# A change to a kernel

A Trainium2 kernel in raw Bass. Each change is traced through the code before it is run; then its result is given, and at the end why.

## The inputs

From the reference program:

~~~python
kernel_name = 'mk_sandwich_d2_jaxref_r8_ad9cd8'
~~~

The reference program's inputs, by name, type and shape:

~~~text
L0_attn_x: float32 [1, 2048, 128]
L0_attn_W_qkv: float32 [128, 384]
L0_attn_b_qkv: float32 [384]
L0_attn_W_proj: float32 [128, 128]
L0_attn_b_proj: float32 [128]
L0_ffn_wi: float32 [512, 128]
L0_ffn_bi: float32 [512]
L0_ffn_wo: float32 [128, 512]
L0_ffn_bo: float32 [128]
L0_ffn_lora_A: float32 [8, 16, 128]
L0_ffn_lora_B: float32 [8, 512, 16]
L0_ffn_gate_w: float32 [8, 128]
L0_ffn_gate_b: float32 [8]
L1_attn_Wq: float32 [128, 1024]
L1_attn_Wkv: float32 [128, 2048]
L1_attn_Wo: float32 [1024, 128]
L1_attn_bo: float32 [128]
L1_attn_pre_proj: float32 [16, 16]
L1_attn_post_proj: float32 [16, 16]
L1_attn_mem_k: float32 [16, 16, 64]
L1_attn_mem_v: float32 [16, 16, 64]
L1_ffn_ln_w: float32 [128]
L1_ffn_ln_b: float32 [128]
L1_ffn_router_w: float32 [128, 8]
L1_ffn_gate_w: float32 [8, 128, 256]
L1_ffn_up_w: float32 [8, 128, 256]
L1_ffn_down_w: float32 [8, 256, 128]
L1_ffn_sh_gate: float32 [128, 256]
L1_ffn_sh_up: float32 [128, 256]
L1_ffn_sh_down: float32 [256, 128]
~~~

## The kernel

This version passes the check below. Parts that the changes do not touch are left out, as marked.

~~~python
from contextlib import ExitStack
import concourse.bass as bass
from concourse import mybir
ALU = mybir.AluOpType
ACT = mybir.ActivationFunctionType
AX = mybir.AxisListType
F32 = mybir.dt.float32
P = 128
TOK = 2048
NT = TOK // P
E0 = 8
FF = 512
H1, DH, MEM, TOPK = 16, 64, 16, 64
INNER = H1 * DH
UNITS = NT * H1
WIDE = MEM + TOK
FI = 256
EPS = 1e-5
LOW = 2.0 ** -30
FILL = -1.0
NS = 3
SC = 1024
BIG_ = 2.0 ** 90
RANGE = 60000.0
NEAR = 2.0 ** -11
SLACK = 2.0 ** -14
CH = 16
HALF = 2.0 ** 23
CUT = 56
CONSTS = 4 + 2 * E0 + 9
GU = 4
NG = UNITS // GU
F16 = mybir.dt.float16
BF16 = mybir.dt.bfloat16
_INS = ['L0_attn_x', 'L0_attn_W_qkv', 'L0_attn_b_qkv', 'L0_ffn_wi', 'L0_ffn_bi', 'L0_ffn_wo', 'L0_ffn_bo',
# ... lines 36 to 39 left out
def wide(t):
    return MEM + P * (t + 1)
def slots(t):
    return -(-P * (t + 1) // SC)
def lists(row, n, c):
    k = n // 64 + (4 * c < n % 64)
    return bass.AP(tensor=row.tensor, offset=row.offset + 4 * c, ap=[list(row.ap[0]), [64, k], [1, 4]])
class Fills:
    def __init__(self):
        self.names, self.engine = [], []
    def add(self, name, engine):
        self.names.append(name)
        self.engine.append(engine)
    def index(self, name):
        return self.names.index(name)
    def drained(self, n):
        return self.engine[:n + 1].count(self.engine[n])
# ... lines 57 to 95 left out
def plan_slots():
    names = [("q", 0, 0, 0)]
    for k in range(NG):
        names.append(("m", k, 0, 0))
        for i in range(GU):
            if i == GU - 1 and k + 1 < NG:
                names.append(("q", k + 1, 0, 0))
            names += [("s", k, i, c) for c in range(slots(k // 4))]
    return names
def plan_turns():
    names = []
    for k in range(NG):
        names += [("p", k, j) for j in range(k // 4 + 1)]
        names.append(("m", k, 0))
    return names
# ... lines 111 to 117 left out
    def up(n):
        for i in range(2):
            f.add(("g", *divmod(n, 4), i), "act")
            f.add(("u", *divmod(n, 4), i), "dve")
# ... lines 122 to 127 left out
def build(nc, out, x, Wqkv, bqkv, wi, bi, wo, bo0, loraA, loraB, gate_w, gate_b, Wq, Wkv, Wo, bo1, pre, mem_k, mem_v,
          ln_w, ln_b, router_w, gw1, uw1, dw1, shg, shu, shd):
    fills, ffills = plan_fills(), plan_ffn1()
    with ExitStack() as ctx:
        def sb(name, shape, dt=F32):
            return ctx.enter_context(nc.sbuf_tensor(name, shape, dt))
        def sem(name):
            return ctx.enter_context(nc.semaphore(name))
        X = sb("X", [P, NT, P])
        Y = sb("Y", [P, NT, P])
        hT = sb("hT", [P, TOK])
        R = sb("R", [P, (NS * GU + 2) * WIDE])
        WP = sb("WP", [P, 4096])
        G = sb("G", [P, H1, P])
        Mk = sb("Mk", [P, H1 * MEM])
        qT = sb("qT", [P, 2, GU, P])
        M = sb("M", [P, H1, P])
        MV = sb("MV", [2 * GU * MEM, 2, 512])
        Zs = sb("Zs", [P, 512])
# ... lines 147 to 150 left out
        r9 = sb("r9", [P, GU, 9])
        hit = sb("hit", [P, GU, 9])
        place = sb("place", [P, 9])
# ... lines 154 to 158 left out
        cnt = sb("cnt", [P, 2, GU])
        idx = sb("idx", [P, GU])
# ... lines 161 to 166 left out
        rden = sb("rden", [P, GU])
        bob = sb("bob", [P, P])
# ... lines 169 to 186 left out
        SA = R[:, 0:16512]
        BIG = R[:, 16512:16512 + 12288]
        w0 = WP[:, :]
        PT = WP[:, 0:2048].rearrange("p (r c) -> p r c", r=4)
        ACC = WP[:, 2048:4096].rearrange("p (t c) -> p t c", t=NT)
# ... lines 192 to 217 left out
        mk_r = SA[0:MEM, 8192:9216]
        Wv_r = SA[:, 9216:10240]
        pre_b = SA[:, 10240:10368].rearrange("p (c k) -> p c k", c=8)
        WqT = SA[:, 4096:5120].rearrange("p (c n) -> p c n", c=8)
        WkT = SA[:, 5120:6144].rearrange("p (c n) -> p c n", c=8)
        mkT = SA[:, 10368:10496].rearrange("p (c m) -> p c m", c=8)
        mv_r = SA[0:MEM, 10496:11520]
        WvT = SA[:, 11520:12544].rearrange("p (c n) -> p c n", c=8)
        mvT = SA[:, 12544:12672].rearrange("p (c m) -> p c m", c=8)
        WvZ = SA[:, 13184:15232].rearrange("p (c e n) -> p c e n", c=8, e=2)
        mvZ = SA[:, 15232:16256].rearrange("p (c e m) -> p c e m", c=8, e=2)
        mkS = SA[:, 2048:4096].rearrange("p (c k m) -> p c k m", c=8, k=H1)
        S = R[:, 0:NS * GU * WIDE].rearrange("p (r i n) -> p r i n", r=NS, i=GU)
        A = R[:, NS * GU * WIDE:(NS * GU + 2) * WIDE].rearrange("p (r n) -> p r n", r=2)
        F = sb("F", [P, GU, WIDE], BF16)
        gw_sb = SA[:, 0:2304].rearrange("p (e i) -> p e i", e=E0 + 1)
        uw_sb = SA[:, 2304:4608].rearrange("p (e i) -> p e i", e=E0 + 1)
        dw_sb = SA[:, 4608:6912].rearrange("p (e i d) -> p e i d", e=E0 + 1, i=2)
        N1 = SA[:, 6912:8960].rearrange("p (t c) -> p t c", t=NT)
        xsT = SA[:, 11008:13056]
        lnw = SA[:, 13056:13312].rearrange("p (a c) -> p a c", a=2)
        sg = BIG[:, 0:2048].rearrange("p (r c) -> p r c", r=4)
        hm = BIG[:, 2048:6144].rearrange("p (r i c) -> p r i c", r=4, i=2)
        XS = BIG[:, 6144:8192].rearrange("p (t c) -> p t c", t=NT)
        WkS = BIG[:, 4096:4096 + 8192].rearrange("p (r c k n) -> p r c k n", r=2, c=8, k=4)
        banks = [ctx.enter_context(nc.psum_tensor(f"bank{n}", [P, 2, 512] if n < 4 and n % 2 == 0 else [P, 512], F32))
                 for n in (0, 2, 4, 5, 6, 7)]
        bank = [banks[0][:, 0, :], banks[0][:, 1, :], banks[1][:, 0, :], banks[1][:, 1, :],
                banks[2][:, :], banks[3][:, :], banks[4][:, :], banks[5][:, :]]
        score = [banks[0][:, :, :].rearrange("p a b -> p (a b)"), banks[1][:, :, :].rearrange("p a b -> p (a b)")]
        s_x, s_w0, s_stage, s_wa, s_wf, s_ln = (sem(n) for n in ("s_x", "s_w0", "s_stage", "s_wa", "s_wf", "s_ln"))
        s_const = sem("s_const")
        s_dve = sem("s_dve")
# ... lines 251 to 264 left out
        s_out = sem("s_out")
        s_wv, s_ones = sem("s_wv"), sem("s_ones")
        s_sfill, s_sdrain = sem("s_sfill"), sem("s_sdrain")
        s_cut = sem("s_cut")
        s_cnt = sem("s_cnt")
        s_eight = sem("s_eight")
        s_lose = sem("s_lose")
        s_prob = sem("s_prob")
        s_pm = sem("s_pm")
        s_tfill, s_tdrain = sem("s_tfill"), sem("s_tdrain")
        s_pv = sem("s_pv")
        s_zs = sem("s_zs")
        s_yb, s_acc = sem("s_yb"), sem("s_acc")
        s_y1 = sem("s_y1")
        s_sig_in, s_sig = sem("s_sig_in"), sem("s_sig")
        s_ffill, s_fdrain_a, s_fdrain_v = (sem(n) for n in ("s_ffill", "s_fdrain_a", "s_fdrain_v"))
        slot_of = {name: n for n, name in enumerate(plan_slots())}
        turn_of = {name: n for n, name in enumerate(plan_turns())}
        def last_slot(k, i):
            return slot_of["s", k, i, slots(k // 4) - 1]
        def turned(k):
            return turn_of["p", k, k // 4] + 1
        def half(k):
            return slice(GU * MEM * (k % 2), GU * MEM * (k % 2) + GU * MEM)
        def blocks_before(k):
            return sum(j // 4 + 1 for j in range(k))
        block = ctx.enter_context(nc.Block())
        @block.sync
        def _(sp):
            sp.dma_start(X[:, :, :], x[0].rearrange("(t p) c -> p t c", p=P)).then_inc(s_x, 16)
            sp.dma_start(Wqkv_sb, Wqkv).then_inc(s_w0, 16)
            sp.dma_start(wi_r, wi.rearrange("(f p) c -> p f c", p=P)).then_inc(s_stage, 16)
            sp.dma_start(wo_r, wo).then_inc(s_stage, 16)
            for f in range(4):
                sp.dma_start(lB_r[:, f], loraB[:, f * P:(f + 1) * P, :].rearrange("e f r -> f e r")).then_inc(s_stage, 16)
            sp.dma_start(lA_r, loraA.rearrange("e r c -> (e r) c")).then_inc(s_stage, 16)
            sp.dma_start(gw_r, gate_w).then_inc(s_stage, 16)
            sp.wait_ge(s_tfill, turned(NG - 1))
            sp.wait_ge(s_pm, NG)
            sp.dma_start(lnw[:, 0, :], ln_w.rearrange("(a n) -> a n", a=1).to_broadcast([P, P])).then_inc(s_ln, 16)
            sp.dma_start(lnw[:, 1, :], ln_b.rearrange("(a n) -> a n", a=1).to_broadcast([P, P])).then_inc(s_ln, 16)
            sp.dma_start(gw_sb[:, 0:E0, :], gw1.rearrange("e c i -> c e i")).then_inc(s_wf, 16)
            sp.dma_start(uw_sb[:, 0:E0, :], uw1.rearrange("e c i -> c e i")).then_inc(s_wf, 16)
            sp.dma_start(dw_sb[:, 0:E0], dw1.rearrange("e (i p) d -> p e i d", p=P)).then_inc(s_wf, 16)
            sp.dma_start(gw_sb[:, E0, :], shg).then_inc(s_wf, 16)
            sp.dma_start(uw_sb[:, E0, :], shu).then_inc(s_wf, 16)
            sp.dma_start(dw_sb[:, E0], shd.rearrange("(i p) d -> p i d", p=P)).then_inc(s_wf, 16)
            sp.wait_ge(s_y1, 1)
            sp.dma_start(out[0].rearrange("(t p) c -> p t c", p=P), X[:, :, :]).then_inc(s_out, 16)
            sp.wait_ge(s_out, 16)
        @block.gpsimd
        def _(pool):
            pool.memset(ident[:, :], 0.0).then_inc(s_pool, 1)
            pool.memset(cmask[:, :], 0.0).then_inc(s_pool, 1)
            pool.memset(bdm[:, :], 1.0).then_inc(s_pool, 1)
            pool.memset(onerow[:, :], 1.0).then_inc(s_const, 1)
            pool.memset(tworow[:, :], 2.0).then_inc(s_const, 1)
            pool.memset(kvr[:, :, 256:257], 1.0).then_inc(s_const, 1)
            pool.memset(ownb[:, :, :], 1.0).then_inc(s_pool, 1)
            pool.memset(hot[:, :, :], 0.0).then_inc(s_pool, 1)
            pool.memset(full[:, 0:1], 1.0).then_inc(s_pool, 1)
            pool.memset(full[:, 1:2], 0.0).then_inc(s_pool, 1)
            pool.memset(place[:, 0:1], 0.0).then_inc(s_const, 1)
            for n in range(E0):
                pool.memset(rank8[:, :, n:n + 1], float(E0 - n)).then_inc(s_const, 1)
                pool.memset(place[:, n + 1:n + 2], float(n + 1)).then_inc(s_const, 1)
            pool.wait_ge(s_pool, 7)
            pool.affine_select(out=ident[:, :], in_=ident[:, :], compare_op=ALU.not_equal, fill=1.0, base=0,
                               pattern=[[-1, P]], channel_multiplier=1).then_inc(s_const, 1)
            pool.affine_select(out=cmask, in_=cmask, compare_op=ALU.is_ge, fill=FILL, base=0,
                               pattern=[[-1, P]], channel_multiplier=1).then_inc(s_pool, 1)
            b3 = bdm[:, :].rearrange("p (b m) -> p b m", b=16)
            pool.affine_select(out=b3, in_=b3, compare_op=ALU.is_ge, fill=0.0, base=0,
                               pattern=[[-8, 16], [0, 8]], channel_multiplier=1).then_inc(s_pool, 1)
            pool.affine_select(out=ownb[:, :, :], in_=ownb[:, :, :], compare_op=ALU.is_ge, fill=0.0, base=0,
                               pattern=[[-GU * MEM, 2], [-MEM, GU]], channel_multiplier=1).then_inc(s_pool, 1)
            pool.memset(hot[:, :, P - 1:P], 1.0).then_inc(s_const, 1)
            for n, fill in ((0, 0.0), (1, FILL / 2)):
                pool.affine_select(out=full[:, n:n + 1], in_=full[:, n:n + 1], compare_op=ALU.is_ge, fill=fill,
                                   base=MEM + 1 - TOPK, pattern=[[0, 1]], channel_multiplier=1).then_inc(s_const, 1)
            pool.wait_ge(s_pool, 10)
            pool.wait_ge(s_const, 4 + 2 * E0 + 4)
            pool.affine_select(out=b3, in_=b3, compare_op=ALU.is_ge, fill=0.0, base=7,
                               pattern=[[8, 16], [0, 8]], channel_multiplier=-1).then_inc(s_const, 1)
            pool.affine_select(out=ownb[:, :, :], in_=ownb[:, :, :], compare_op=ALU.is_ge, fill=0.0, base=MEM - 1,
                               pattern=[[GU * MEM, 2], [MEM, GU]], channel_multiplier=-1).then_inc(s_const, 1)
            pool.tensor_copy(cmaskb[:, :], cmask).then_inc(s_const, 1)
            pool.tensor_copy(identb[:, :], ident[:, :]).then_inc(s_const, 1)
            pool.tensor_scalar(nidentb[:, :], ident[:, :], -1.0, None, ALU.mult).then_inc(s_const, 1)
        @block.scalar
        def _(act):
            acts = [0]
            def link(ins):
                acts[0] += 1
                ins.then_inc(s_act, 1)
                act.wait_ge(s_act, acts[0])
            def drain(name, dst, func=ACT.Copy, src=lambda b: b, **kw):
                n = fills.index(name)
                act.wait_ge(s_fill, n + 1)
                act.activation(dst, src(bank[n % 8]), func, **kw).then_inc(s_drain_a, 1)
            def sqrt(n):
                act.wait_ge(s_var, n)
                act.activation(std[:, :], mv[:, :, 1], ACT.Sqrt).then_inc(s_std, 1)
# ... lines 368 to 377 left out
            act.dma_start(mv_r.rearrange("m (h d) -> m h d", h=H1), mem_v.rearrange("h m d -> m h d")).then_inc(s_wa, 16)
            act.dma_start(bob[:, :], bo1.rearrange("(a n) -> a n", a=1).to_broadcast([P, P])).then_inc(s_wa, 16)
            act.dma_start(mk_r.rearrange("m (h d) -> m h d", h=H1), mem_k.rearrange("h m d -> m h d")).then_inc(s_wa, 16)
            act.dma_start(Wo_sb, Wo.rearrange("(c p) n -> p c n", p=P)).then_inc(s_wa, 16)
            for j in range(2):
                act.dma_start(pre_b[DH * j:DH * (j + 1)],
                              pre.rearrange("(c j) k -> j c k", j=2)[j:j + 1].to_broadcast([DH, 8, H1])).then_inc(s_wa, 16)
            sqrt(1)
            for b in range(4):
# ... lines 387 to 398 left out
            act.activation(lAT, bank[n % 8][:, 0:P], ACT.Copy)
            act.activation(gwT[:, :], bank[n % 8][:, P:P + E0], ACT.Copy).then_inc(s_drain_a, 1)
            sqrt(3)
            for b in range(4):
# ... lines 403 to 426 left out
            for g in range(4):
                drain(("MV", g), MV[half(g), g // 2, :], src=lambda k: k[0:GU * MEM, :])
            act.wait_ge(s_drain_a, fills.engine.count("act"))
            act.wait_ge(s_const, CONSTS)
            for g in range(2):
                act.activation(MV[half(g), :, :].rearrange("p g (i c) -> p g i c", c=P)[:, :, :, P - 1],
                               ownb[half(g), g, :].unsqueeze(1).to_broadcast([GU * MEM, 2, GU]), ACT.Copy)\
                    .then_inc(s_ones, 1)
            def drain_slot(name):
                kind, k, i, c = name
                n = slot_of[name]
                src = score[n % 2]
                act.wait_ge(s_sfill, n + 1)
                if kind == "q":
                    act.activation(qT[:, k % 2].rearrange("p h n -> p (h n)"), src[:, 0:GU * P], ACT.Copy)\
                        .then_inc(s_sdrain, 1)
                elif kind == "m":
                    if k >= NS:
                        act.wait_ge(s_tfill, turned(k - NS))
                        act.wait_ge(s_pm, k - NS + 1)
                    act.activation(S[:, k % NS, :, 0:MEM], src[:, 0:GU * MEM].rearrange("p (i m) -> p i m", i=GU), ACT.Copy)\
                        .then_inc(s_sdrain, 1)
                else:
                    w = min(SC, P * (k // 4 + 1) - SC * c)
                    act.activation(S[:, k % NS, i, MEM + SC * c:MEM + SC * c + w], src[:, 0:w], ACT.Copy)\
                        .then_inc(s_sdrain, 1)
            def slots_of(k):
                return [name for name in plan_slots()
                        if name[1] == k and name[0] != "q" or name[0] == "q" and name[1] == k + 1]
            def late_from(k):
                return 1 + 2 * slots(k // 4)
            def drain_early(k):
                for name in slots_of(k)[:late_from(k)]:
                    drain_slot(name)
            def drain_late(k, first, last=None):
                if k < NG:
                    for name in slots_of(k)[late_from(k):][first:last]:
                        drain_slot(name)
            def count_above(k, i):
                u = GU * k + i
                n = wide(k // 4)
                if u:
                    act.wait_ge(s_cnt, u)
                act.wait_ge(s_cut, k + 1)
                act.activation(A[:, 0, 0:n], S[:, k % NS, i, 0:n], ACT.Sign, bias=cutb[:, k % 2, i:i + 1], scale=BIG_,
                               accum_out=cnt[:, k % 2, i:i + 1]).then_inc(s_cnt, 1)
            def exponent(k, i):
                n = wide(k // 4)
                act.wait_ge(s_lose, k + 1)
                row = S[:, k % NS, i, 0:n]
                act.activation(row, row, ACT.Exp, bias=negm[:, k % 2, i:i + 1], scale=1.0 / LOW).then_inc(s_prob, 1)
            def drain_turn(k, j):
                n, b = turn_of["p", k, j], blocks_before(k) + j
                act.wait_ge(s_tfill, n + 1)
                if b >= 4:
                    act.wait_ge(s_pv, b - 3)
                act.activation(PT[:, b % 4, :], bank[4 + n % 2], ACT.Relu).then_inc(s_tdrain, 1)
            def drain_rest(k):
                n = turn_of["m", k, 0]
                act.wait_ge(s_tfill, n + 1)
                if k:
                    act.wait_ge(s_yb, k)
                act.activation(PmT[half(k), :], bank[4 + n % 2][0:GU * MEM, 0:P], ACT.Copy).then_inc(s_tdrain, 1)
                act.wait_ge(s_pv, blocks_before(k + 1))
                act.activation(Zs[:, :], bank[6], ACT.Copy).then_inc(s_zs, 1)
            drain_slot(("q", 0, 0, 0))
            drain_early(0)
            drain_late(0, 0)
            drain_early(1)
            for p in range(NG + 1):
                turns = list(range((p - 1) // 4 + 1)) if p >= 1 else []
                if p >= 1:
                    for i in range(GU):
                        exponent(p - 1, i)
                        drain_late(p + 1, i, i + 1)
                    drain_late(p + 1, GU)
                    for j in turns[0:3]:
                        drain_turn(p - 1, j)
                else:
                    drain_late(1, 0)
                if p < NG:
                    for i in range(GU):
                        count_above(p, i)
                        for j in turns[3 + i:4 + i]:
                            drain_turn(p - 1, j)
                if p >= 1:
                    for j in turns[7 if p < NG else 3:]:
                        drain_turn(p - 1, j)
                    drain_rest(p - 1)
                if p + 2 < NG:
                    drain_early(p + 2)
            def fdrain(name, dst, func=ACT.Copy, **kw):
                n = ffills.index(name)
                act.wait_ge(s_ffill, n + 1)
                act.activation(dst, bank[n % 8], func, **kw).then_inc(s_fdrain_a, 1)
            sqrt(6)
            sqrt(7)
            sqrt(8)
            for b in range(4):
                fdrain(("xf", b), hT[:, 512 * b:512 * b + 512])
            act.wait_ge(s_sig_in, 1)
            act.activation(sm[:, 5, :], sm[:, 4, :], ACT.Sigmoid).then_inc(s_sig, 1)
            for b in range(4):
                fdrain(("xs", b), xsT[:, 512 * b:512 * b + 512])
            for e in range(E0 + 1):
                for b in range(4):
                    for i in range(2):
                        k = (e * 4 + b) * 2 + i
                        if k >= 4:
                            m = (k - 4) // 2
                            act.wait_ge(s_fdrain_v, ffills.drained(ffills.index(("u", *divmod(m, 4), k % 2))))
                        fdrain(("g", e, b, i), sg[:, k % 4, :], ACT.Silu)
            sqrt(9)
        @block.tensor
        def _(pe):
            def open_fill(name):
                n = fills.index(name)
                if n >= 8:
                    m = n - 8
                    pe.wait_ge(s_drain_a if fills.engine[m] == "act" else s_drain_v, fills.drained(m))
                return bank[n % 8]
            def turn_rows(which, count, src):
                pe.wait_ge(s_rows, count)
                for b in range(4):
                    k = open_fill((which[0], which[1], b))
                    for i in range(4):
                        last = pe.transpose(k[:, P * i:P * i + P], src[:, 4 * b + i, :], ident[:, :])
                    last.then_inc(s_fill, 1)
# ... lines 555 to 618 left out
            def mids(b):
                for n in range(8):
                    k = open_fill(("mid", b, n))
                    f = n % 4
                    pe.matmul(k, wiT[:, P * f:P * f + P], hT[:, 512 * b:512 * b + 512], start=True, stop=False)
                    pe.matmul(k, lBT[:, P * f:P * f + P], pickT[:, n // 4, 512 * b:512 * b + 512], start=False, stop=True)\
                        .then_inc(s_fill, 1)
# ... lines 626 to 675 left out
            for g in range(4):
# ... lines 677 to 680 left out
                last.then_inc(s_fill, 1)
            pe.wait_ge(s_drain_a, fills.engine.count("act"))
            pe.wait_ge(s_drain_v, fills.engine.count("dve"))
            pe.wait_ge(s_ones, 3)
            def open_slot(name):
                n = slot_of[name]
                if n >= 2:
                    pe.wait_ge(s_sdrain, n - 1)
                return score[n % 2]
            def queries(k):
                t, g = divmod(k, 4)
                to = open_slot(("q", k, 0, 0))
                for i in range(GU):
                    last = pe.matmul(to[:, P * i:P * i + P], G[:, GU * g + i, :], hT[:, P * t:P * t + P], start=True, stop=True)
                last.then_inc(s_sfill, 1)
            def memories(k):
                t, g = divmod(k, 4)
                to = open_slot(("m", k, 0, 0))
                pe.matmul(to[:, 0:GU * MEM], hT[:, P * t:P * t + P], Mk[:, GU * MEM * g:GU * MEM * g + GU * MEM], start=True,
                          stop=True).then_inc(s_sfill, 1)
# ... lines 701 to 728 left out
            def turn_memory(k):
                n = turn_of["m", k, 0]
                pe.wait_ge(s_tdrain, n - 1)
                pe.wait_ge(s_pm, k + 1)
                pe.transpose(bank[4 + n % 2][0:GU * MEM, 0:P], Pm[:, :, :].rearrange("p i m -> p (i m)"), ident[:, :])\
                    .then_inc(s_tfill, 1)
            def product(k, j):
                pe.wait_ge(s_tdrain, turn_of["p", k, j] + 1)
                if j == 0 and k:
                    pe.wait_ge(s_zs, k)
                pe.matmul(bank[6], Y[:, j, :], PT[:, (blocks_before(k) + j) % 4, :], start=(j == 0), stop=(j == k // 4))\
                    .then_inc(s_pv, 1)
            def values(k):
                t = k // 4
                turn(k, 0)
                for j in range(t + 1):
                    if j < t:
                        turn(k, j + 1)
                    else:
                        turn_memory(k)
                    product(k, j)
            def outputs(k):
                g = k % 4
                pe.wait_ge(s_tdrain, turn_of["m", k, 0] + 1)
                if k:
                    pe.wait_ge(s_acc, k)
                pe.matmul(bank[7], PmT[half(k), :], MV[half(k), g // 2, :], start=True, stop=False, skip_group_check=True)
                pe.wait_ge(s_zs, k + 1)
                for i in range(GU):
                    last = pe.matmul(bank[7][:, P * i:P * i + P], Zs[:, P * i:P * i + P], M[:, GU * g + i, :], start=False,
                                     stop=True, skip_group_check=True)
                last.then_inc(s_yb, 1)
            def group_scores(k):
                memories(k)
                scores(k, 0)
                scores(k, 1)
                scores(k, 2)
                if k + 1 < NG:
                    queries(k + 1)
                scores(k, 3)
# ... lines 769 to 778 left out
            def open_ffill(name):
                n = ffills.index(name)
                if n >= 8:
                    m = n - 8
                    pe.wait_ge(s_fdrain_a if ffills.engine[m] == "act" else s_fdrain_v, ffills.drained(m))
                return bank[n % 8]
            pe.wait_ge(s_rows, 4)
# ... lines 786 to 804 left out
            def up(n):
                e, b = divmod(n, 4)
                src = (xsT if e < E0 else hT[:, :])[:, 512 * b:512 * b + 512]
                for i in range(2):
                    for kind, w in (("g", gw_sb), ("u", uw_sb)):
                        k = open_ffill((kind, e, b, i))
                        pe.matmul(k, w[:, e, P * i:P * i + P], src, start=True, stop=True).then_inc(s_ffill, 1)
            def down(n):
                e, b = divmod(n, 4)
                pe.wait_ge(s_fdrain_v, ffills.drained(ffills.index(("u", e, b, 1))))
                k = open_ffill(("d", e, b))
                for i in range(4):
                    for c in range(2):
                        last = pe.matmul(k[:, P * i:P * i + P], hm[:, n % 4, c, P * i:P * i + P], dw_sb[:, e, c, :],
                                         start=(c == 0), stop=(c == 1))
                last.then_inc(s_ffill, 1)
# ... lines 821 to 826 left out
        def _(dve):
            done = [0]
            def mark(ins):
                done[0] += 1
                ins.then_inc(s_dve, 1)
            def link(ins):
                mark(ins)
                dve.wait_ge(s_dve, done[0])
            norms = [0]
            def normalize(src, dst):
                norms[0] += 1
                for t in range(NT):
                    mark(dve.bn_stats(st6[:, t, :], src[:, t, :]))
                dve.wait_ge(s_dve, done[0])
                for t in range(NT):
                    mark(dve.bn_aggr(mv[:, t, :], st6[:, t, :]))
                dve.wait_ge(s_dve, done[0])
                dve.tensor_scalar(mv[:, :, 1], mv[:, :, 1], EPS, None, ALU.add).then_inc(s_var, 1)
                dve.wait_ge(s_std, norms[0])
                link(dve.reciprocal(rstd[:, :], std[:, :]))
                for t in range(NT):
                    mark(dve.tensor_scalar(dst[:, t, :], src[:, t, :], mv[:, t, 0:1], rstd[:, t:t + 1],
                                           ALU.subtract, ALU.mult))
                dve.wait_ge(s_dve, done[0])
            def drained(name):
                n = fills.index(name)
                dve.wait_ge(s_fill, n + 1)
                return bank[n % 8]
            def bc(ap, n):
                return ap.unsqueeze(len(ap.shape)).to_broadcast(list(ap.shape) + [n])
            T1r = T1.rearrange("p (t c) -> p t c", t=NT)
# ... lines 858 to 876 left out
            dve.wait_ge(s_drain_v, 5)
            dve.wait_ge(s_dve, done[0])
            dve.tensor_scalar(kvm[:, P:P + 16], bdm[:, :].rearrange("p (b m) -> p b m", b=16)[:, :, 0], ksum, None,
                              ALU.mult).then_inc(s_kvm, 1)
            for b in range(8):
                k = drained(("att", b)).rearrange("p (t c) -> p t c", t=2)
# ... lines 883 to 897 left out
            link(dve.tensor_reduce(sm[:, 0, :], L, AX.X, ALU.max))
            dve.tensor_tensor(L, L, bc(sm[:, 0, :], E0), ALU.subtract).then_inc(s_logit, 1)
            dve.wait_ge(s_exp, 1)
            link(dve.tensor_reduce(sm[:, 1, :], L, AX.X, ALU.add))
            dve.wait_ge(s_const, CONSTS)
            def first_max(values, best, onehot):
                link(dve.tensor_reduce(best, values, AX.X, ALU.max))
                link(dve.tensor_tensor(tmp, values, bc(best, E0), ALU.is_equal))
                link(dve.tensor_tensor(tmp, tmp, rank8[:, :, :], ALU.mult))
                link(dve.tensor_reduce(sm[:, 7, :], tmp, AX.X, ALU.max))
                link(dve.tensor_tensor(onehot, tmp, bc(sm[:, 7, :], E0), ALU.is_equal))
# ... lines 909 to 914 left out
            for n in range(2):
                for b in range(4):
# ... lines 917 to 919 left out
                    if n == 1:
                        ins.then_inc(s_drain_v, 1)
                    else:
                        mark(ins)
                dve.wait_ge(s_dve, done[0])
                if n:
                    dve.wait_ge(s_drain_v, fills.drained(fills.index(("lowrank", 3))))
                dve.sem_inc(s_pick, 1)
            for b in range(4):
                k = drained(("ffn0", b))
                for i in range(4):
                    t = 4 * b + i
                    ins = dve.tensor_scalar(Y[:, t, :], k[:, P * i:P * i + P], sm[:, 2, t:t + 1], None, ALU.mult)
                    if i < 3:
                        mark(ins)
                ins.then_inc(s_drain_v, 1)
                if b == 1:
                    dve.wait_ge(s_wa, 16 * 9)
                    link(dve.tensor_scalar(pre_b, pre_b, DH ** -0.5 * LOW, None, ALU.mult))
            dve.wait_ge(s_dve, done[0])
            dve.wait_ge(s_drain_v, fills.drained(fills.index(("ffn0", 3))))
            dve.wait_ge(s_drain_a, fills.drained(fills.index("memk")))
            dve.tensor_tensor(mkS, mkT.unsqueeze(2).to_broadcast([P, 8, H1, MEM]), bc(pre_b, MEM), ALU.mult)\
                .then_inc(s_mkS, 1)
            for g in range(4):
                if g >= 2:
                    dve.wait_ge(s_fill, fills.index(("G", g - 2)) + 1)
                for c in range(8):
                    ins = dve.tensor_tensor(WkS[:, g % 2, c], WkT[:, c, :].unsqueeze(1).to_broadcast([P, 4, P]),
                                            bc(pre_b[:, c, 4 * g:4 * g + 4], P), ALU.mult)
                    if c < 7:
                        mark(ins)
                ins.then_inc(s_WkS, 1)
            dve.wait_ge(s_drain_a, fills.drained(fills.index("memv")))
            mark(dve.tensor_copy(sm[:, 4, 0:8], WvT[:, :, P - 1]))
# ... lines 955 to 958 left out
            for e in range(2):
                own = slice(DH * e, DH * e + DH)
                mark(dve.tensor_tensor(WvZ[own, :, e, :], WvT[own], bc(sm[own, 4, 0:8], P), ALU.subtract))
                for j in range(2):
                    m0 = MEM * (2 * j + e)
                    mark(dve.tensor_copy(mvZ[own, j::2, e, m0:m0 + MEM], mvT[own, j::2, :]))
            mark(dve.tensor_tensor(Wo_sb, Wo_sb, bc(sm[:, 5, 0:8], P), ALU.subtract))
            link(dve.tensor_scalar(bob[:, :], bob[:, :], sm[:, 6, 0:1], None, ALU.subtract))
            dve.sem_inc(s_wv, 1)
            dve.wait_ge(s_WkS, 4)
            dve.wait_ge(s_mkS, 1)
            normalize(Y, T1r)
            link(dve.tensor_tensor(X[:, :, :], X[:, :, :], T1r, ALU.add))
            normalize(X, Y)
            dve.sem_inc(s_rows, 1)
            dve.wait_ge(s_fill, fills.index(("h", 2, 3)) + 1)
            dve.memset(Y[:, :, P - 1:P], 1.0).then_inc(s_ones, 1)
            dve.wait_ge(s_fill, fills.index(("MV", 3)) + 1)
            link(dve.memset(ACC[:, :, P - 1:P], 0.0))
            link(dve.memset(doubts[:, :, :], 0.0))
            def list_step(k, first, count):
                if k >= NG:
                    return
                n = wide(k // 4)
                for m in range(first, first + count):
                    i, c = divmod(m, CH)
                    if c == 0:
                        dve.wait_ge(s_sdrain, last_slot(k, i) + 1)
                    mark(dve.max(cand[:, :, c, i], lists(S[:, k % NS, i, 0:n], n, c)))
            def pivots(k):
                def beside(step, ins):
                    mark(ins)
                    stage = done[0]
                    list_step(k + 1, 4 * step, 4)
                    dve.wait_ge(s_dve, stage)
                    return step + 1
                dve.wait_ge(s_dve, done[0])
                mark(dve.tensor_reduce(top[:, :], cand[:, 0].rearrange("p l u -> p u l"), AX.X, ALU.max))
                link(dve.tensor_scalar(W16[:, 0, :], cand[:, :, :, :].rearrange("p r l u -> p (r l u)"), 1.0 / LOW, -RANGE,
                                       ALU.mult, ALU.max))
                flip, runs, step = 0, 8, 0
                while runs < TOPK:
                    inner = 8 * CH * GU // (2 * runs)
                    src = W16[:, flip, :].rearrange("p (r h n) -> p r h n", r=runs, h=2)
                    flip = 1 - flip
                    dst = W16[:, flip, :].rearrange("p (h r n) -> p h r n", h=2, r=runs)
                    mark(dve.tensor_tensor(dst[:, 0], src[:, :, 0, :], src[:, ::-1, 1, :], ALU.max))
                    step = beside(step, dve.tensor_tensor(dst[:, 1], src[:, :, 0, :], src[:, ::-1, 1, :], ALU.min))
                    d = runs // 2
                    while d:
                        src = W16[:, flip, :].rearrange("p (r h n) -> p r h n", h=2, n=d * inner)
                        flip = 1 - flip
                        dst = W16[:, flip, :].rearrange("p (r h n) -> p r h n", h=2, n=d * inner)
                        mark(dve.tensor_tensor(dst[:, :, 0, :], src[:, :, 0, :], src[:, :, 1, :], ALU.max))
                        step = beside(step, dve.tensor_tensor(dst[:, :, 1, :], src[:, :, 0, :], src[:, :, 1, :], ALU.min))
                        d //= 2
                    runs *= 2
                src = W16[:, flip, :].rearrange("p (r h u) -> p r h u", h=2, u=GU)
                dst = W16[:, 1 - flip, 0:CUT * GU].rearrange("p (r u) -> p r u", u=GU)
                beside(step, dve.tensor_tensor(dst, src[:, 0:CUT, 0, :], src[:, CUT - 1::-1, 1, :], ALU.max))
                link(dve.tensor_reduce(piv[:, :], dst.rearrange("p r u -> p u r"), AX.X, ALU.min))
                mark(dve.tensor_scalar(negm[:, k % 2, :], top[:, :], -1.0 / LOW, None, ALU.mult))
                link(dve.tensor_scalar(cutt[:, :], piv[:, :], -BIG_ * LOW * (1 - NEAR), BIG_ * LOW * SLACK,
                                       ALU.mult, ALU.add))
                link(dve.scalar_tensor_tensor(out=cutb[:, k % 2, :], in0=piv[:, :], scalar=-BIG_ * LOW * (1 + NEAR),
                                              in1=cutt[:, :], op0=ALU.mult, op1=ALU.max))
                dve.sem_inc(s_cut, 1)
            def below(k, i):
                u, n = GU * k + i, wide(k // 4)
                row = S[:, k % NS, i, 0:n]
                if i == 0:
                    link(dve.tensor_scalar(r9[:, :, 0], cutb[:, k % 2, :], -1.0 / BIG_, None, ALU.mult))
                link(dve.scalar_tensor_tensor(out=A[:, 1, 0:n], in0=row, scalar=r9[:, i, 0:1], in1=row, op0=ALU.is_gt,
                                              op1=ALU.subtract, reverse1=True))
                dve.max(r9[:, i, 1:9], A[:, 1, 0:n]).then_inc(s_eight, 1)
                dve.wait_ge(s_eight, u + 1)
            def gather_step(k, n):
                if k < 0:
                    return dve.memset(rden[:, :], 1.0)
                if n == 0:
                    dve.wait_ge(s_yb, k + 1)
                    return dve.reciprocal(rden[:, :], bank[7].rearrange("p (i c) -> p i c", i=GU)[:, :, P - 1])
                t, g, i = k // 4, k % 4, n - 1
                y = ACC[:, t, 0:P - 1]
                return dve.scalar_tensor_tensor(out=y, in0=bank[7][:, P * i:P * i + P - 1], scalar=rden[:, i:i + 1],
                                                in1=bob[:, 0:P - 1] if g == 0 and i == 0 else y, op0=ALU.mult,
                                                op1=ALU.add)
            def mask(k, i):
                n = wide(k // 4)
                mark(dve.tensor_scalar(F[:, i, 0:n], S[:, k % NS, i, 0:n], thr[:, i:i + 1], 4.0, ALU.is_lt, ALU.mult))
            def settle(k):
                n = wide(k // 4)
                rest, eight = A[:, 1, 0:n], r9[:, 0, 1:9]
                dve.drain()
                dve.tensor_reduce(doubts[:, 0, 0:GU], doubt[:, :].rearrange("p (g i) -> p i g", i=GU), AX.X, ALU.max)
                dve.drain()
                dve.transpose(doubts[:, 1, :], doubts[:, 0, :])
                dve.drain()
                dve.tensor_reduce(doubts[:, 0, 0:1], doubts[:, 1, :], AX.X, ALU.max)
                dve.drain()
                dve.transpose(doubts[:, 1, :], doubts[:, 0, :])
# ... lines 1060 to 1062 left out
                with dve.Fori(0, GU) as i:
                    row = R[:, bass.ds(i * WIDE + (k % NS) * GU * WIDE, n)]
                    with dve.If(dve.value_load(flag[0:1, bass.ds(i + 1, 1)], min_val=0, max_val=1) != 0):
# ... lines 1066 to 1072 left out
                        dve.max(eight, rest)
                        dve.drain()
                        dve.tensor_copy(thr[:, bass.ds(i, 1)], eight[:, 7:8])
                        dve.tensor_scalar(F[:, :, :].rearrange("p i n -> p (i n)")[:, bass.ds(i * WIDE, n)], row, eight[:, 7:8],
                                          4.0, ALU.is_lt, ALU.mult)
                        dve.drain()
            def threshold(k):
                t = k // 4
                n = wide(t)
                th = thr[:, :]
                dve.wait_ge(s_cnt, GU * k + GU)
                dve.wait_ge(s_eight, GU * k + GU)
                mark(dve.tensor_scalar(idx[:, :], cnt[:, k % 2, :], -0.5, TOPK - n / 2 + 0.25, ALU.mult, ALU.add))
                mark(dve.scalar_tensor_tensor(out=tie[:, :], in0=r9[:, :, 1], scalar=-BIG_, in1=cutb[:, k % 2, :],
                                              op0=ALU.mult, op1=ALU.is_le))
                link(gather_step(k - 2, 0))
                mark(dve.tensor_scalar(idx[:, :], idx[:, :], HALF, -HALF, ALU.add, ALU.add))
                link(gather_step(k - 2, 1))
                mark(dve.tensor_tensor(hit[:, :, :], place[:, :].unsqueeze(1).to_broadcast([P, GU, 9]), bc(idx[:, :], 9),
                                       ALU.is_equal))
                link(gather_step(k - 2, 2))
                mark(dve.tensor_tensor(hit[:, :, :], hit[:, :, :], r9[:, :, :], ALU.mult))
                link(gather_step(k - 2, 3))
                mark(dve.tensor_reduce(th, hit[:, :, :], AX.X, ALU.add))
                last = gather_step(k - 2, 4)
                if k >= 2:
                    last.then_inc(s_acc, 1)
                    dve.wait_ge(s_acc, k - 1)
                dve.wait_ge(s_dve, done[0])
                if t == 0:
                    link(dve.tensor_scalar(th, th, full[:, 0:1], full[:, 1:2], ALU.mult, ALU.add))
                for g in range(4):
                    rows_g = slice(32 * g, 32 * g + 32)
                    mark(dve.scalar_tensor_tensor(out=doubt[:, GU * g:GU * g + GU], in0=th[rows_g, :], scalar=0.0,
                                                  in1=tie[rows_g, :], op0=ALU.is_equal, op1=ALU.max))
                judged = done[0]
                if k:
                    dve.wait_ge(s_tfill, turned(k - 1))
                mask(k, 0)
                dve.wait_ge(s_dve, judged)
                mark(dve.tensor_reduce(doubts[:, 0, 0:1], doubt[:, :], AX.X, ALU.max))
                judged = done[0]
                mask(k, 1)
                dve.wait_ge(s_dve, judged)
                mark(dve.transpose(doubts[:, 1, :], doubts[:, 0, :]))
                judged = done[0]
                mask(k, 2)
                dve.wait_ge(s_dve, judged)
                mark(dve.tensor_reduce(flag[:, 0:1], doubts[0:1, 1, :], AX.X, ALU.max))
                judged = done[0]
                mask(k, 3)
                dve.wait_ge(s_dve, judged)
                doubtful = dve.value_load(flag[0:1, 0:1], min_val=0, max_val=1)
                with dve.If(doubtful != 0):
                    settle(k)
                dve.wait_ge(s_dve, done[0])
                dve.sem_inc(s_lose, 1)
            def memory_weights(k):
                dve.wait_ge(s_prob, GU * k + GU)
                if k:
                    dve.wait_ge(s_tfill, turn_of["m", k - 1, 0] + 1)
                dve.scalar_tensor_tensor(out=Pm[:, :, :], in0=F[:, :, 0:MEM], scalar=1.0, in1=S[:, k % NS, :, 0:MEM],
                                         op0=ALU.is_lt, op1=ALU.mult).then_inc(s_pm, 1)
            list_step(0, 0, CH * GU)
            for p in range(NG):
                pivots(p)
                if p >= 1:
                    memory_weights(p - 1)
                for i in range(GU):
                    below(p, i)
                threshold(p)
            memory_weights(NG - 1)
            for k in (NG - 2, NG - 1):
                for n in range(5):
                    link(gather_step(k, n))
                dve.sem_inc(s_acc, 1)
            normalize(ACC, N1)
            link(dve.tensor_tensor(X[:, :, :], X[:, :, :], N1, ALU.add))
            normalize(X, Y)
            normalize(Y, N1)
            dve.wait_ge(s_ln, 48)
            link(dve.tensor_tensor(N1, N1, lnw[:, 0, :].unsqueeze(1).to_broadcast([P, NT, P]), ALU.mult))
            dve.tensor_tensor(N1, N1, lnw[:, 1, :].unsqueeze(1).to_broadcast([P, NT, P]), ALU.add).then_inc(s_rows, 1)
            n = ffills.index("logit1")
            dve.wait_ge(s_ffill, n + 1)
            dve.tensor_copy(L.rearrange("p t e -> p (t e)"), bank[n % 8][:, 0:NT * E0]).then_inc(s_fdrain_v, 1)
            dve.wait_ge(s_fdrain_v, 1)
            first_max(L, sm[:, 4, :], oh1)
            dve.sem_inc(s_sig_in, 1)
            dve.wait_ge(s_sig, 1)
            dve.tensor_tensor(XS, N1, bc(sm[:, 5, :], P), ALU.mult).then_inc(s_rows, 1)
            def ff(name):
                n = ffills.index(name)
                dve.wait_ge(s_ffill, n + 1)
                return bank[n % 8]
            def hidden(n):
                e, b = divmod(n, 4)
                if n >= 4:
                    dve.wait_ge(s_ffill, ffills.index(("d", *divmod(n - 4, 4))) + 1)
                for i in range(2):
                    dve.wait_ge(s_fdrain_a, ffills.drained(ffills.index(("g", e, b, i))))
                    dve.tensor_tensor(hm[:, n % 4, i, :], sg[:, (2 * n + i) % 4, :], ff(("u", e, b, i)), ALU.mult)\
                        .then_inc(s_fdrain_v, 1)
            def gather(n):
# ... lines 1177 to 1184 left out
                for i in range(4):
# ... lines 1186 to 1188 left out
                    if i < 3:
                        mark(ins)
                ins.then_inc(s_fdrain_v, 1)
            hidden(0)
            for n in range(4 * (E0 + 1)):
                if n + 1 < 4 * (E0 + 1):
                    hidden(n + 1)
                gather(n)
            dve.wait_ge(s_dve, done[0])
            dve.wait_ge(s_fdrain_v, ffills.engine.count("dve"))
            normalize(Y, N1)
            dve.tensor_tensor(X[:, :, :], X[:, :, :], N1, ALU.add).then_inc(s_y1, 1)
def kernel(**inputs):
# ... lines 1202 to 1206 left out
    for name in _INS:
        a = np.ascontiguousarray(inputs[name])
        arrays[f"in_{name}"] = a
        args.append(nc.dram_tensor(f"in_{name}", a.shape, mybir.dt.from_np(a.dtype), kind="ExternalInput").ap())
    out = nc.dram_tensor("out", (1, TOK, P), F32, kind="ExternalOutput").ap()
# ... lines 1212 to 1214 left out
~~~

## The check

Each version is built for the chip and then run in the instruction-level simulator with its race detector on. The run must end, and the outputs must be finite and agree with the reference within bounds. A version can fail by a data race, a semaphore race, a deadlock, NaN or inf, wrong values, a read of memory that it has not written, or a refusal by the build. The simulator fills memory that was never written with NaN and refuses most reads of bytes that still belong to an earlier tile. The race detector takes semaphore waits and drains, with what follows from them, as order. Queue order serves between TensorE's matmuls and transposes, except in the row-tile case below; on another engine it does not order a compute instruction's write after an earlier compute instruction's read, whatever the distance. It also counts as data races, when nothing orders them, two engines on one PSUM bank and 32-partition quadrant, reads included; two matmuls from different row tiles of one tiling mode into one bank and quadrant; and two Pool instructions in which different Q7 cores both read or both write the same 16 partitions, the cores being counted from each operand's start partition. A wait on an engine's compute instruction covers its earlier compute instructions. Most reads of SBUF or PSUM bytes last written under another tensor's name are refused, padding included.

## Change 1, to the kernel above

~~~diff
--- before.py
+++ after.py
@@ -227,6 +227,7 @@
         WvZ = SA[:, 13184:15232].rearrange("p (c e n) -> p c e n", c=8, e=2)
         mvZ = SA[:, 15232:16256].rearrange("p (c e m) -> p c e m", c=8, e=2)
         mkS = SA[:, 2048:4096].rearrange("p (c k m) -> p c k m", c=8, k=H1)
+        heads = Zs[:, :].rearrange("p (i c) -> p i c", i=GU)
         S = R[:, 0:NS * GU * WIDE].rearrange("p (r i n) -> p r i n", r=NS, i=GU)
         A = R[:, NS * GU * WIDE:(NS * GU + 2) * WIDE].rearrange("p (r n) -> p r n", r=2)
         F = sb("F", [P, GU, WIDE], BF16)
@@ -275,6 +276,10 @@
         s_pv = sem("s_pv")
         s_zs = sem("s_zs")
         s_yb, s_acc = sem("s_yb"), sem("s_acc")
+        s_rden = sem("s_rden")
+        s_zero = sem("s_zero")
+        s_heads = sem("s_heads")
+        s_sum = sem("s_sum")
         s_y1 = sem("s_y1")
         s_sig_in, s_sig = sem("s_sig_in"), sem("s_sig")
         s_ffill, s_fdrain_a, s_fdrain_v = (sem(n) for n in ("s_ffill", "s_fdrain_a", "s_fdrain_v"))
@@ -351,6 +356,22 @@
             pool.tensor_copy(cmaskb[:, :], cmask).then_inc(s_const, 1)
             pool.tensor_copy(identb[:, :], ident[:, :]).then_inc(s_const, 1)
             pool.tensor_scalar(nidentb[:, :], ident[:, :], -1.0, None, ALU.mult).then_inc(s_const, 1)
+            pool.wait_ge(s_zero, 1)
+            for k in range(NG):
+                t, g = divmod(k, 4)
+                pool.wait_ge(s_rden, k + 1)
+                pool.tensor_tensor(heads[:, :, 0:P - 1], heads[:, :, 0:P - 1],
+                                   rden[:, :].unsqueeze(2).to_broadcast([P, GU, P - 1]), ALU.mult).then_inc(s_sum, 1)
+                pool.wait_ge(s_sum, 3 * k + 1)
+                pool.tensor_tensor(heads[:, 0:2, 0:P - 1], heads[:, 0:2, 0:P - 1], heads[:, 2:4, 0:P - 1], ALU.add)\
+                    .then_inc(s_sum, 1)
+                pool.wait_ge(s_sum, 3 * k + 2)
+                pool.tensor_tensor(heads[:, 0, 0:P - 1], heads[:, 0, 0:P - 1], heads[:, 1, 0:P - 1], ALU.add)\
+                    .then_inc(s_sum, 1)
+                pool.wait_ge(s_sum, 3 * k + 3)
+                pool.tensor_tensor(ACC[:, t, 0:P - 1], heads[:, 0, 0:P - 1], bob[:, 0:P - 1] if g == 0 else ACC[:, t, 0:P - 1],
+                                   ALU.add).then_inc(s_acc, 1)
+                pool.wait_ge(s_acc, k + 1)
         @block.scalar
         def _(act):
             acts = [0]
@@ -470,6 +491,9 @@
                 act.wait_ge(s_cut, k + 1)
                 act.activation(A[:, 0, 0:n], S[:, k % NS, i, 0:n], ACT.Sign, bias=cutb[:, k % 2, i:i + 1], scale=BIG_,
                                accum_out=cnt[:, k % 2, i:i + 1]).then_inc(s_cnt, 1)
+            def drain_heads(k):
+                act.wait_ge(s_yb, k + 1)
+                act.activation(Zs[:, :], bank[7], ACT.Copy).then_inc(s_heads, 1)
             def exponent(k, i):
                 n = wide(k // 4)
                 act.wait_ge(s_lose, k + 1)
@@ -488,6 +512,8 @@
                     act.wait_ge(s_yb, k)
                 act.activation(PmT[half(k), :], bank[4 + n % 2][0:GU * MEM, 0:P], ACT.Copy).then_inc(s_tdrain, 1)
                 act.wait_ge(s_pv, blocks_before(k + 1))
+                if k:
+                    act.wait_ge(s_acc, k)
                 act.activation(Zs[:, :], bank[6], ACT.Copy).then_inc(s_zs, 1)
             drain_slot(("q", 0, 0, 0))
             drain_early(0)
@@ -500,6 +526,8 @@
                         exponent(p - 1, i)
                         drain_late(p + 1, i, i + 1)
                     drain_late(p + 1, GU)
+                    if p >= 2:
+                        drain_heads(p - 2)
                     for j in turns[0:3]:
                         drain_turn(p - 1, j)
                 else:
@@ -515,6 +543,7 @@
                     drain_rest(p - 1)
                 if p + 2 < NG:
                     drain_early(p + 2)
+            drain_heads(NG - 1)
             def fdrain(name, dst, func=ACT.Copy, **kw):
                 n = ffills.index(name)
                 act.wait_ge(s_ffill, n + 1)
@@ -751,7 +780,7 @@
                 g = k % 4
                 pe.wait_ge(s_tdrain, turn_of["m", k, 0] + 1)
                 if k:
-                    pe.wait_ge(s_acc, k)
+                    pe.wait_ge(s_heads, k)
                 pe.matmul(bank[7], PmT[half(k), :], MV[half(k), g // 2, :], start=True, stop=False, skip_group_check=True)
                 pe.wait_ge(s_zs, k + 1)
                 for i in range(GU):
@@ -976,6 +1005,7 @@
             dve.wait_ge(s_fill, fills.index(("MV", 3)) + 1)
             link(dve.memset(ACC[:, :, P - 1:P], 0.0))
             link(dve.memset(doubts[:, :, :], 0.0))
+            dve.sem_inc(s_zero, 1)
             def list_step(k, first, count):
                 if k >= NG:
                     return
@@ -989,7 +1019,7 @@
                 def beside(step, ins):
                     mark(ins)
                     stage = done[0]
-                    list_step(k + 1, 4 * step, 4)
+                    list_step(k + 1, 3 * step, 3)
                     dve.wait_ge(s_dve, stage)
                     return step + 1
                 dve.wait_ge(s_dve, done[0])
@@ -1032,17 +1062,9 @@
                                               op1=ALU.subtract, reverse1=True))
                 dve.max(r9[:, i, 1:9], A[:, 1, 0:n]).then_inc(s_eight, 1)
                 dve.wait_ge(s_eight, u + 1)
-            def gather_step(k, n):
-                if k < 0:
-                    return dve.memset(rden[:, :], 1.0)
-                if n == 0:
-                    dve.wait_ge(s_yb, k + 1)
-                    return dve.reciprocal(rden[:, :], bank[7].rearrange("p (i c) -> p i c", i=GU)[:, :, P - 1])
-                t, g, i = k // 4, k % 4, n - 1
-                y = ACC[:, t, 0:P - 1]
-                return dve.scalar_tensor_tensor(out=y, in0=bank[7][:, P * i:P * i + P - 1], scalar=rden[:, i:i + 1],
-                                                in1=bob[:, 0:P - 1] if g == 0 and i == 0 else y, op0=ALU.mult,
-                                                op1=ALU.add)
+            def weigh_heads(k):
+                dve.wait_ge(s_heads, k + 1)
+                dve.reciprocal(rden[:, :], heads[:, :, P - 1]).then_inc(s_rden, 1)
             def mask(k, i):
                 n = wide(k // 4)
                 mark(dve.tensor_scalar(F[:, i, 0:n], S[:, k % NS, i, 0:n], thr[:, i:i + 1], 4.0, ALU.is_lt, ALU.mult))
@@ -1082,23 +1104,19 @@
                 th = thr[:, :]
                 dve.wait_ge(s_cnt, GU * k + GU)
                 dve.wait_ge(s_eight, GU * k + GU)
-                mark(dve.tensor_scalar(idx[:, :], cnt[:, k % 2, :], -0.5, TOPK - n / 2 + 0.25, ALU.mult, ALU.add))
+                def beside(ins, first, count):
+                    mark(ins)
+                    link_ = done[0]
+                    list_step(k + 1, 3 * CH + first, count)
+                    dve.wait_ge(s_dve, link_)
                 mark(dve.scalar_tensor_tensor(out=tie[:, :], in0=r9[:, :, 1], scalar=-BIG_, in1=cutb[:, k % 2, :],
                                               op0=ALU.mult, op1=ALU.is_le))
-                link(gather_step(k - 2, 0))
-                mark(dve.tensor_scalar(idx[:, :], idx[:, :], HALF, -HALF, ALU.add, ALU.add))
-                link(gather_step(k - 2, 1))
-                mark(dve.tensor_tensor(hit[:, :, :], place[:, :].unsqueeze(1).to_broadcast([P, GU, 9]), bc(idx[:, :], 9),
-                                       ALU.is_equal))
-                link(gather_step(k - 2, 2))
-                mark(dve.tensor_tensor(hit[:, :, :], hit[:, :, :], r9[:, :, :], ALU.mult))
-                link(gather_step(k - 2, 3))
-                mark(dve.tensor_reduce(th, hit[:, :, :], AX.X, ALU.add))
-                last = gather_step(k - 2, 4)
-                if k >= 2:
-                    last.then_inc(s_acc, 1)
-                    dve.wait_ge(s_acc, k - 1)
-                dve.wait_ge(s_dve, done[0])
+                beside(dve.tensor_scalar(idx[:, :], cnt[:, k % 2, :], -0.5, TOPK - n / 2 + 0.25, ALU.mult, ALU.add), 0, 3)
+                beside(dve.tensor_scalar(idx[:, :], idx[:, :], HALF, -HALF, ALU.add, ALU.add), 3, 3)
+                beside(dve.tensor_tensor(hit[:, :, :], place[:, :].unsqueeze(1).to_broadcast([P, GU, 9]), bc(idx[:, :], 9),
+                                         ALU.is_equal), 6, 3)
+                beside(dve.tensor_tensor(hit[:, :, :], hit[:, :, :], r9[:, :, :], ALU.mult), 9, 3)
+                beside(dve.tensor_reduce(th, hit[:, :, :], AX.X, ALU.add), 12, 4)
                 if t == 0:
                     link(dve.tensor_scalar(th, th, full[:, 0:1], full[:, 1:2], ALU.mult, ALU.add))
                 for g in range(4):
@@ -1138,14 +1156,15 @@
                 pivots(p)
                 if p >= 1:
                     memory_weights(p - 1)
+                if p >= 2:
+                    weigh_heads(p - 2)
                 for i in range(GU):
                     below(p, i)
                 threshold(p)
             memory_weights(NG - 1)
             for k in (NG - 2, NG - 1):
-                for n in range(5):
-                    link(gather_step(k, n))
-                dve.sem_inc(s_acc, 1)
+                weigh_heads(k)
+            dve.wait_ge(s_acc, NG)
             normalize(ACC, N1)
             link(dve.tensor_tensor(X[:, :, :], X[:, :, :], N1, ALU.add))
             normalize(X, Y)
~~~

### Trace

1. The diff, hunk by hunk.
   - `heads`: a [128, 4, 128] view of `Zs`.
   - Semaphores `s_rden`, `s_zero`, `s_heads` and `s_sum` are added.
   - Pool gains, per group k, a multiply by `rden`, two adds inside `heads`, and an add into `ACC[:, t, 0:127]`.
   - ACT gains `drain_heads(k)`, bank 7 to `Zs`. `drain_rest(k)` gains a wait on `s_acc` >= k.
   - `drain_heads(p - 2)` is placed after the late drains, and `drain_heads(NG - 1)` after the loop.
   - PE `outputs` waits `s_heads` in place of `s_acc`.
   - DVE: `s_zero` increment; list steps in `pivots` shrink from 4 to 3; `gather_step` gives way to `weigh_heads`; `threshold` takes the remaining list steps; the tail waits `s_acc` >= NG.

2. List coverage. In `pivots`, runs=8 gives 1+3 calls of `beside`, runs=16 gives 1+4, runs=32 gives 1+5, and the final max gives one more, so 16 calls. Before, 16*4 = 64 = CH*GU. Now 16*3 = 48, i.e. units 0 to 2. `threshold` starts at 3*CH = 48 with (0,3), (3,3), (6,3), (9,3), (12,4), reaching 64. Each of the 64 (i, c) pairs is listed once. At m=48, c is 0, so the wait on `last_slot(k + 1, 3) + 1` is emitted. For k = NG-1 the function returns at once.

3. Are the moved `cand` writes safe? `pivots(k)` reads `cand` and links those reads before the first list step. The moved writes come later, and `pivots(k+1)` opens with `dve.wait_ge(s_dve, done[0])`, which covers them. The S slot they read, (k+1)%3, is next altered by `exponent(k+1)`, behind `s_lose` >= k+2, raised after DVE's full wait. Group k+4 reuses the slot later still. Closed.

4. The chain in `threshold`. `tie` is marked first, then the `idx` op. The first `wait_ge(s_dve, link_)` covers both, since a wait covers earlier instructions. Each of idx, idx, hit, hit, th is waited before the next reads it; list marks come after `link_` is captured, so the target is the intended instruction. The removed wait on `done[0]` before the `doubt` step would have covered nothing more that is needed: th and tie are complete, and outstanding `dve.max` results go only to `cand`.

5. Zs on its first trips. In ACT trip p=1, `drain_rest(0)` writes Zs and raises `s_zs` to 1. PE `outputs(0)` reads it and raises `s_yb` to 1. In trip p=2, `drain_heads(0)` waits `s_yb` >= 1, so its overwrite follows both the PE reads and the earlier ACT write. `s_heads` becomes 1. DVE p=2 runs `weigh_heads(0)`, reads column 127, and `s_rden` becomes 1. Pool waits 1, multiplies, adds, and `s_acc` becomes 1. ACT's `drain_rest(1)` waits `s_acc` >= 1 and `s_yb` >= 1, then refills Zs. Pool has finished reading and had itself waited for the reciprocal, so both readers are ordered before the refill.

6. Can `rden` be overwritten early? `weigh_heads(k+1)` waits `s_heads` >= k+2, from `drain_heads(k+1)`. ACT issues that after `drain_rest(k+1)`, which waited `s_acc` >= k+1. Pool was done with group k. In the tail, `weigh_heads(NG-1)` (k=63) waits 64; `drain_rest(63)` had waited `s_acc` >= 63. The same chain holds.

7. Pool's chain. The Trainium skill's GPSIMD page says consecutive Pool instructions are no barrier between Q7 cores. Here each in-place step waits on 3k+1, 3k+2, 3k+3, then `s_acc` k+1; for k=63 the sums are 190, 191, 192. All operands start at partition 0 over 128 partitions, so core ownership also agrees. All operands lie in SBUF; Pool never touches bank 7. The multiply touches columns 0 to 126, leaving the denominator column alone. Shapes: [128,4,127], [128,2,127], [128,127].

8. Values. The two adds form h0+h2 and h1+h3, then their sum. The last add takes `bob` for g=0 and `ACC` otherwise, so each t receives four groups plus one bias. That is the removed sum in another order, a rounding-level change. `ACC` column 127 stays 0 from the memset.

9. First reads and start. `s_zero` is raised after linked memsets, and `bob` was linked earlier on DVE, so Pool sees both. The fill of `heads` reaches Pool through `s_heads`, DVE's wait and `s_rden`. `ACC` is in WP, whose earlier uses were finished before the DVE memset in the same way as before; the first Pool write is later still, behind PE's `s_yb`.

10. Bank 7. Writer PE `outputs(k)` waits `s_heads` >= k, so ACT has finished reading group k-1. ACT reads only after `s_yb` >= k+1. DVE no longer reads the bank. No two engines meet there. The FFN's reuse follows `pe.wait_ge(s_rows, 4)`, which is behind DVE's `s_acc` >= 64 and so behind `drain_heads(63)`.

11. Does the new ACT wait close a cycle? Take trip p=10. ACT does exponents of group 9, late drains of 11, then `drain_heads(8)`, needing `outputs(8)`. That needs `s_heads` >= 8 (`drain_heads(7)`, trip 9), and the PmT and Zs drains of group 8 (`drain_rest(8)`, trip 9). All precede. The PE main loop is left out; even with the scores of group 11 between `values(8)` and `outputs(8)`, their slots are drained before the new wait. A single turn of group 9 ahead would not need a later drain either. An order putting all of `values(9)` first would block, but no printed line shows it.

12. Does `drain_rest(9)`, waiting `s_acc` >= 9, wait on itself? It needs Pool group 8, thus `weigh_heads(8)` in DVE trip 10. Before it, `pivots(10)` lists group 11 units 0 to 2, drained by ACT at the end of trip 9 (units 0 and 1) and earlier in trip 10 (unit 2), and `memory_weights(9)` needs the exponents of group 9 and the memory turn of 8, both earlier. `threshold(10)` comes after. From other engines `count_above(10)` needs only `s_cut`, from `pivots(10)`. In the tail, `drain_rest(63)` needs `weigh_heads(62)`, placed after `memory_weights(63)`, whose exponents precede it. No cycle.

13. The tail. `normalize(ACC, N1)` overwrites the S region and `normalize(X, Y)` overwrites Y. `s_acc` >= 64 implies Pool group 63, DVE's reciprocal, `drain_heads(63)`, and `s_yb` 64, thus all attention matmuls. Linked gathers used to provide this through `s_yb`; the new wait covers as much. The `s_acc` targets agree with one increment per group by one engine.

14. Weighing. No fault follows from the printed lines. The riskiest new access is ACT's refill of `Zs` in `drain_rest`, against Pool's and DVE's reads of `heads`; it is closed by `act.wait_ge(s_acc, k)`. The remaining doubt is the PE order in the left-out loop. The forecast is that the run ends with right values.

Verdict before the run: it passes the check (chance of passing: 87 in 100).

### Result

The version passed the check. It also gave the right result on a Trainium2 chip.

## Why change 1 passed

A near version failed with a semaphore race:

~~~text
SemaphoreRace: PE (I-6377) waits for semaphore $130 s_ones >= 3, which can be met by DVE (I-16571) (incremented it to 1), DVE (I-16577) (incremented it to 2), Activation (I-910) (incremented it to 3) and also by DVE (I-16571) (incremented it to 1), Activation (I-910) (incremented it to 3), Activation (I-911) (incremented it to 4): on hardware the wait may pass after either.
~~~

From that version to this one:

~~~diff
--- before.py
+++ after.py
@@ -278,4 +278,5 @@
         s_yb, s_acc = sem("s_yb"), sem("s_acc")
         s_rden = sem("s_rden")
+        s_zero = sem("s_zero")
         s_heads = sem("s_heads")
         s_sum = sem("s_sum")
@@ -356,5 +357,5 @@
             pool.tensor_copy(identb[:, :], ident[:, :]).then_inc(s_const, 1)
             pool.tensor_scalar(nidentb[:, :], ident[:, :], -1.0, None, ALU.mult).then_inc(s_const, 1)
-            pool.wait_ge(s_ones, 4)
+            pool.wait_ge(s_zero, 1)
             for k in range(NG):
                 t, g = divmod(k, 4)
@@ -1005,5 +1006,5 @@
             link(dve.memset(ACC[:, :, P - 1:P], 0.0))
             link(dve.memset(doubts[:, :, :], 0.0))
-            dve.sem_inc(s_ones, 1)
+            dve.sem_inc(s_zero, 1)
             def list_step(k, first, count):
                 if k >= NG:
~~~

The easiest thing to break was the start signal for Pool, raised after DVE's linked memsets. This version gives that signal its own semaphore: `dve.sem_inc(s_zero, 1)` and `pool.wait_ge(s_zero, 1)`.

The near version raised `s_ones` instead. PE's `pe.wait_ge(s_ones, 3)` was counted for exactly three increments: DVE's memset of `Y[:, :, P - 1:P]` and ACT's two writes of `ownb` into `MV`. A fourth lets 3 be reached by DVE twice plus ACT's I-910, with I-911 still open. The message lists exactly that set beside DVE once plus both ACT increments. With `s_zero` separate, 3 is again the full total. The rule that a wait may not be met with the help of an increment that it did not count, where that increment is ordered neither after the wait nor after the counted ones, comes from the check and the message.

The `Zs` buffer, now shared by two uses, holds too. `drain_heads(k)` waits `s_yb` >= k+1, so PE has read the old contents. `drain_rest(k)` waits `act.wait_ge(s_acc, k)`, so Pool has finished the previous group, itself behind DVE's reciprocal through `s_rden`. Pool's in-place steps are separated by waits on `s_sum` or `s_acc`. The Trainium skill's GPSIMD Engine Reference asks for such a wait where a Pool instruction reads partitions that a different core wrote; here every operand starts at partition 0, so each core reads only its own partitions, and the waits give the order that the check does not take from Pool's queue.

The trace in hindsight. Steps 5 to 7 and 12 carried the forecast: the Zs and `rden` lifetimes, Pool's chain and the absence of a cycle. The recount agrees: 4+5+6+1 = 16 calls, 48+16 = 64 lists, and Pool's sums end at 190, 191, 192.

There are two gaps. Step 9 uses `s_zero` only as order for the memsets and never counts `s_ones` against `pe.wait_ge(s_ones, 3)`, the place where the near version fell. Step 12 does not place `threshold(p)`'s new wait for unit 3 of group p+1; ACT drains that slot in trip p before `drain_heads(p - 2)`, so it closes.

Step 11 rested on the left-out PE loop. The pass settles that door in the simulator, and the chip gave the right result.

To carry over. When a change needs a new start signal between engines, add up every increment of the semaphore that carries it against each existing wait. An extra increment on one whose wait expects the full total lets that wait pass with a producer missing, unless the extra one is ordered after the wait or after the increments that the wait counted.
